# A change to a kernel

A Trainium2 kernel in raw Bass. Each change is traced through the code before it is run; then its result is given, and at the end why.

## The inputs

The reference program's inputs, by name, type and shape:

~~~text
x: float32 [8, 512, 512]
ctx_1024: float32 [8, 77, 512]
L0_xattn_Wq: float32 [512, 512]
L0_xattn_bq: float32 [512]
L0_xattn_Wk: float32 [512, 512]
L0_xattn_bk: float32 [512]
L0_xattn_Wv: float32 [512, 512]
L0_xattn_bv: float32 [512]
L0_xattn_Wo: float32 [512, 512]
L0_xattn_bo: float32 [512]
L0_ffn_ln1_weight: float32 [512]
L0_ffn_ln1_bias: float32 [512]
L0_ffn_ln2_weight: float32 [512]
L0_ffn_ln2_bias: float32 [512]
L0_ffn_qkv_weight: float32 [768, 512]
L0_ffn_proj_weight: float32 [512, 512]
L0_ffn_router_weight: float32 [512, 8]
L0_ffn_moe_w1: float32 [8, 512, 1024]
L0_ffn_moe_w2: float32 [8, 1024, 512]
~~~

## The kernel

This version passes the check below. Parts that the changes do not touch are left out, as marked.

~~~python
from contextlib import ExitStack
import concourse.bass as bass
from concourse import mybir
F32 = mybir.dt.float32
F32R = mybir.dt.float32r
I32 = mybir.dt.int32
F16 = mybir.dt.float16
ALU = mybir.AluOpType
ACT = mybir.ActivationFunctionType
X = mybir.AxisListType.X
P = 128
S = 8
L = 512
D = 512
KT = D // P
H = 16
DH = D // H
SK = 77
NKV = 4
HQ = H // NKV
QKV = D + 2 * NKV * DH
NC = L // P
NT = S * NC
N = S * L
E = 8
# ... lines 26 to 29 left out
NBLK = E * BPE
GB = 2
GPE = BPE // GB
NG = E * GPE
EPS = 1e-5
SCALE = float(DH) ** -0.5
MASKED = -2.0 ** 100
TB = 32
FX = 7
HUGE = -3e38
# ... lines 40 to 46 stand in the diff
    SMALL += _n
CONST_WIDTHS = (("ranks", E), ("number", NT), ("ramp", P))
# ... lines 49 to 53 left out
class At:
    def __init__(self, c, off, period=8):
        self.c, self.off, self.period = c, off, period
        self.s = off % period
        self.chunk = c + off // period
    def count(self, k, i=0):
        if isinstance(self.c, int):
            return k * (self.period * self.c + self.off) + i
        return self.c * (k * self.period) + (k * self.off + i)
    def turns(self, ring, k=16, i=0):
        return (self.c * (k * (self.period // ring))) + (k * (self.off // ring) + i)
    def within(self, n):
        return not isinstance(self.c, int) or 0 <= self.period * self.c + self.off < n
def need(engine, sem, value):
    if not isinstance(value, int) or value > 0:
        engine.wait_ge(sem, value)
def need_apart(engine, *waits):
    waits = [(sem, v if isinstance(v, int) else engine.to_reg(v)) for sem, v in waits]
    if not all(isinstance(v, int) for _, v in waits):
# ... lines 73 to 75 left out
def bc(ap, axis, shape):
    return ap.unsqueeze(axis).to_broadcast(shape)
def build(nc, a, out):
# ... lines 79 to 83 left out
    with whole:
        def sem(name):
            return whole.enter_context(nc.semaphore(name))
        def keeper(stack):
            def sb(name, shape, dt=F32):
                return stack.enter_context(nc.sbuf_tensor(name, shape, dt))
            return sb
        sb = keeper(whole)
        logits = sb("logits", [P, NT, E])
        tops = sb("tops", [P, NT, 8])
        table = sb("small", [P, SMALL])
        small = {name: table[:, start:start + n] for name, (start, n) in SMALL_PLACES.items()}
        small["all"] = table[:, :]
        lasting, passing, scratch = ExitStack(), ExitStack(), ExitStack()
        with lasting:
# ... lines 99 to 106 left out
            with scratch:
                choice = routing_buffers(keeper(scratch))
        main = ExitStack()
        with main:
            build_main(nc, a, x2d, mid, out2d, z2d, small, logits, tops, choice, rows, weights, groups, keeper(main), sem)
        experts = ExitStack()
        with experts:
            build_experts(nc, out2d, z2d, small, rows, weights, groups, keeper(experts), sem)
# ... lines 115 to 129 stand in the diff
def psum_jobs(i):
    tx, tq, tp, tw = tile(i, 1), tile(i, 2), tile(i, LP), tile(i, LP + 1)
    fz, fq, fs, fo, ft, fr = (tile(i, FF + n) for n in range(6))
# ... lines 133 to 139 stand in the diff
             ("lg", fr, 0, 1), ("qkv", fq, 1, 1)]
    jobs += [("z2t", ft, 0, 1), ("pv", tp, 0, 1), ("pj", fo, 0, 1)]
    return [job for job in jobs if job[1] is not None]
def own_bank(kind, t, j):
# ... lines 144 to 147 left out
    if kind in ("pt", "val"):
        return 4 + j % 2
# ... lines 150 to 156 stand in the diff
        for b in banks:
            user[b] = job
    for n in range(8):
        take(("key", n, 0), [KEY_BANKS[n]])
    for i in range(STEPS):
        if i == LATE:
# ... lines 163 to 169 stand in the diff
            else:
                take((kind, t, j), [4 * half + turn[half] % (2 if half == 0 and i >= LATE else 4)])
# ... lines 172 to 179 stand in the diff
    kT = sb("kT", [P, KT, S * SK])
    va = sb("va", [SK, S, H, DH])
    bo = sb("bo", [P, D])
# ... lines 183 to 187 left out
    pT = sb("pT", [SK, 4, 4, P])
# ... lines 189 to 192 left out
    token_sel = sb("token_sel", [TB, P], F32R)
    token_mask = sb("token_mask", [TB, 16 * TB], F32R)
    expo = sb("expo", [P, 2])
    fx = sb("fx", [P, FX, D])
    h1 = sb("h1", [P, 4, ZW])
# ... lines 198 to 221 left out
    rpj = h1[:, :, 0:D]
    rq = fx[:, 0:4, :]
    rqkv = fx[:, 0:6, :].rearrange("p a d -> p (a d)").rearrange("p (k n) -> p k n", k=KT)
# ... lines 225 to 236 stand in the diff
    with main_psum:
        ps = main_psum.enter_context(nc.psum_tensor("main_ps", [P, 8, 512], F32))
        small_in, wv_in, wq_in, wo_in, qkv_in, pj_in, bias_in, tok_in = (
            sem(n) for n in ("small_in", "wv_in", "wq_in", "wo_in", "qkv_in", "pj_in", "bias_in", "tok_in"))
# ... lines 241 to 243 left out
        fx_in = [sem(f"fx_in{n}") for n in range(FX)]
# ... lines 245 to 257 left out
        place, ousted = psum_plan()
# ... lines 259 to 269 left out
        def bank(kind, t, j=0):
            return ps[:, place[kind, t, j], :]
        def bank_free(pe, kind, t, j=0):
# ... lines 273 to 279 left out
        def link(engine, name, counter, instruction):
            counter[0] += 1
            instruction.then_inc(s[name], 1)
            engine.wait_ge(s[name], counter[0])
# ... lines 284 to 291 left out
        def value_rows(b):
            found = []
            for seq in range(S):
                first, end = max(seq * SK, P * b), min((seq + 1) * SK, P * (b + 1))
# ... lines 296 to 298 left out
        def weight_piece(i):
            n = i - 3
            if not 0 <= n < 8:
                return None
# ... lines 303 to 313 stand in the diff
        def _(sp):
            def load_x(t):
                need(sp, s["xt_mm"], t - 2)
# ... lines 317 to 384 left out
        def _(pool):
            linked = [0]
            def power(dst, var, work):
                link(pool, "pool_link", linked, pool.tensor_scalar(work, var, EPS, None, ALU.add))
                return pool.tensor_tensor(dst, work, expo[:, 0:1], ALU.pow)
            def factors(i):
                f = tile(i, FF - 1)
                if f is not None:
# ... lines 393 to 395 left out
                    link(pool, "pool_link", linked, pool.tensor_scalar(wf[:, 1:2], var, EPS, None, ALU.add))
                    need(pool, s["h0_done"], f - 7)
                    pool.tensor_tensor(rf[:, f % 8, :], wf[:, :], expo[:, :], ALU.pow).then_inc(s["rstd_f"], 1)
# ... lines 399 to 410 stand in the diff
                t = tile(i, LP - 1)
                if t is not None:
                    for half in range(2):
                        pool.wait_ge(s["rec_done"], 2 * t + half + 1)
                        shares = pr[:, t % 2, 2 * half:2 * half + 2, :, :].rearrange("p b g k -> p (b g) k")
                        pool.tensor_tensor(shares, shares, bc(rec[:, t % 2, 8 * half:8 * half + 8], 2, [P, 8, SK]),
# ... lines 417 to 426 stand in the diff
                    pool.wait_ge(s["wo_hi"], 1)
                    pool.tensor_tensor(wo[1][:, :, :], ro, wo[0][:, :, :].bitcast(F32), ALU.subtract)\
# ... lines 429 to 436 left out
                if f is not None:
# ... lines 438 to 440 left out
                    shape = [P, NKV, 4, DH]
# ... lines 442 to 446 left out
                if t is not None:
                    pool.wait_ge(bias_in, 32)
                    pool.wait_ge(xc_in[t % 2], 16 * (t // 2 + 1))
                    pool.tensor_tensor(xc[:, t % 2, :], xc[:, t % 2, :], bo[:, :], ALU.add).then_inc(s["bias_x"], 1)
                if i <= FF:
                    factors(i)
                t = tile(i, -1)
# ... lines 454 to 460 stand in the diff
                if f is not None:
# ... lines 462 to 466 left out
                f = tile(i, FF + 5)
# ... lines 468 to 476 stand in the diff
                                            ALU.mult))
                    pool.tensor_scalar(h1[:, f % 4, D:ZW], same[:, :], share[:, 1:2], None, ALU.max)\
# ... lines 479 to 487 left out
                if i == LATE:
# ... lines 489 to 495 stand in the diff
            def norm_x(t):
                act.wait_ge(s["rstd_x"], t + 1)
                act.activation(xa[:, t % 3, :], xa[:, t % 3, :], ACT.Identity, bias=shift_x[:, t % 2:t % 2 + 1],
                               scale=rx[:, t % 2:t % 2 + 1]).then_inc(s["normed_x"], 1)
# ... lines 500 to 520 left out
            for i in range(STEPS):
# ... lines 522 to 584 left out
                if f is not None:
# ... lines 586 to 592 stand in the diff
                f = tile(i, FF + 5)
                if f is not None:
                    act.wait_ge(s["lg_mm"], f + 1)
                    act.activation(logits[:, f, :], bank("lg", f)[:, 0:E], ACT.Copy).then_inc(s["lg_evac"], 1)
                f = tile(i, FF + 1)
                if f is not None:
                    act.wait_ge(s["qkv_mm"], 2 * f + 2)
                    need(act, s["v_spread"], f - 1)
                    act.activation(vn[:, f % 2, :], bank("qkv", f, 1)[:, P:2 * P], ACT.Copy).then_inc(s["v_kept"], 1)
# ... lines 602 to 605 left out
                if f is not None:
                    act.wait_ge(s["z2t_mm"], f + 1)
                    need(act, s["lg_mm"], f)
# ... lines 609 to 615 stand in the diff
                    act.wait_ge(s["gap"], f + 1)
# ... lines 617 to 632 left out
        def _(dve):
            linked = [0]
            def chained(instruction):
                link(dve, "dve_link", linked, instruction)
# ... lines 637 to 639 left out
            def stats_x(t):
# ... lines 641 to 643 left out
                stats(xa[:, t % 3, :], bnx, mvx[:, t % 2, :]).then_inc(s["stat_x"], 1)
# ... lines 645 to 666 stand in the diff
                    chained(dve.scalar_tensor_tensor(equal[:, 0, :], src, tops[:, t, k:k + 1], ranks, ALU.is_equal,
                                                     ALU.mult))
                    chained(dve.tensor_reduce(first[:, k, t:t + 1], equal[:, 0, :], X, ALU.max))
                    chained(dve.tensor_scalar(hot[:, k, t, :], ranks, first[:, k, t:t + 1], None, ALU.is_equal))
                    if k == 0:
                        chained(dve.scalar_tensor_tensor(rest[:, t, :], hot[:, 0, t, :], HUGE, src, ALU.mult, ALU.add))
                dve.tensor_tensor(choice["both"][:, t, :], hot[:, 0, t, :], hot[:, 1, t, :], ALU.add)\
                   .then_inc(s["counted"], 1)
            def find_slots():
                within, wi, ri, row, blk, over, base, block_start = (
# ... lines 677 to 720 left out
            def take_keys(first, end):
                for n in range(first, end):
                    m, h = divmod(n, 2)
# ... lines 724 to 735 stand in the diff
                    half = slice((t % 2) * P, (t % 2 + 1) * P)
                    dve.tensor_tensor(xT[1][:, :, half], parts(bank("xt", t)), xT[0][:, :, half].bitcast(F32),
                                      ALU.subtract).then_inc(s["xt_lo"], 1)
            take_keys(0, 6)
            def norm_z(i):
                f = tile(i, FF - 1)
                if f is not None:
# ... lines 743 to 745 left out
                    dve.tensor_scalar(z, fx[:, f % FX, :], mvf[:, f % 2, 0:1], rf[:, f % 8, 0:1],
                                      ALU.subtract, ALU.mult).then_inc(s["z_done"], 1)
            def stats_f(i):
                f = tile(i, FF - 1)
                if f is not None:
                    dve.wait_ge(fx_in[f % FX], 64 * (f // FX + 1))
                    need(dve, s["shift_f"], f - 1)
                    stats(fx[:, f % FX, :], bnf, mvf[:, f % 2, :]).then_inc(s["stat_f"], 1)
# ... lines 754 to 764 stand in the diff
                    dve.wait_ge(s["pj_mm"], f + 1)
                    dve.tensor_tensor(h1[:, f % 4, 0:D], bank("pj", f), h1[:, f % 4, 0:D], ALU.add)\
                       .then_inc(s["h1_done"], 1)
                    dve.wait_ge(s["h1_done"], f + 1)
                    stats(h1[:, f % 4, 0:D], bnh, mvh[:, f % 2, :]).then_inc(s["stat_h"], 1)
# ... lines 770 to 778 left out
                    dve.tensor_tensor(x2[:, t % 2, :], bank("wo", t), xc[:, t % 2, :], ALU.add)\
# ... lines 780 to 783 left out
                if f is not None:
# ... lines 785 to 790 stand in the diff
                if f is not None:
                    dve.wait_ge(s["o2_mm"], f + 1)
                    need(dve, s["a_lo"], f)
                    dve.transpose(ao, bank("o2", f)).then_inc(s["ao_done"], 1)
# ... lines 795 to 804 left out
                if t is not None:
                    dve.wait_ge(s["s_mm"], t + 1)
                    dve.wait_ge(s["wo_lo"], 1)
                    scores = ps[:, 0:4, 0:4 * SK].rearrange("p b (g k) -> p b g k", g=4)
# ... lines 809 to 817 left out
                                      ALU.subtract).then_inc(s["a_lo"], 1)
# ... lines 819 to 824 stand in the diff
                                             [P, 2, 4, SK]), ALU.add).then_inc(s["shifted"], 1)
                f = tile(i, FF + 4)
                if f is not None:
                    dve.wait_ge(s["rstd_h"], f + 1)
                    dve.wait_ge(s["base_done"], f + 1)
                    dve.tensor_scalar(h1[:, f % 4, 0:D], h1[:, f % 4, 0:D], mvh[:, f % 2, 0:1], rh[:, f % 2:f % 2 + 1],
                                      ALU.subtract, ALU.mult).then_inc(s["z2_done"], 1)
# ... lines 832 to 838 left out
                if f is not None:
# ... lines 840 to 842 left out
                    dve.transpose(hq, parts(bank("qkv", f, 0))).then_inc(s["q_turned"], 1)
                    dve.wait_ge(s["v_kept"], f + 1)
                    for j in range(4):
                        rows = slice(TB * j, TB * (j + 1))
# ... lines 847 to 852 stand in the diff
                    chained(dve.max(tops[:, f, :], logits[:, f, :]))
                    need(dve, s["gap_exp"], f - 1)
# ... lines 855 to 862 stand in the diff
                if i <= FF:
                    norm_z(i)
                t = tile(i, 2)
                if t is not None:
                    need(dve, s["shared"], 2 * (t - 1))
                    for half in range(2):
                        heads = slice(8 * half, 8 * half + 8)
                        dve.wait_ge(s["exp_done"], 2 * t + half + 1)
                        shares = pr[:, t % 2, 2 * half:2 * half + 2, :, :].rearrange("p b g k -> p (b g) k")
                        chained(dve.tensor_reduce(den[:, heads], shares, X, ALU.add))
# ... lines 873 to 879 stand in the diff
        @block.tensor
        def _(pe):
            def transposes(kind, t, src):
                bank_free(pe, kind, t)
# ... lines 884 to 889 stand in the diff
                if a == 0:
                    bank_free(pe, "place", 0)
                pe.wait_ge(s["counted"], batches)
                for f in range(a, b):
                    both = choice["both"][:, f, :]
                    pe.matmul(places, lower_seq, bc(both, 1, [P, NT, E]), start=f == 0, stop=False)
                    if f + 1 < NT:
                        pe.matmul(places[:, f + 1:NT, :], same_seq, bc(both, 1, [P, NT - 1 - f, E]), start=False,
                                  stop=False)
                    last = pe.matmul(places[:, f, :], ahead, both, start=False, stop=f == NT - 1)
                return last
# ... lines 901 to 909 left out
            for i in range(STEPS):
# ... lines 911 to 915 left out
                if tp is not None:
                    for b in range(4):
                        pe.wait_ge(s["shared"], 2 * tp + b // 2 + 1)
                        bank_free(pe, "pt", tp, b)
                        for g in range(4):
                            last = pe.transpose(bank("pt", tp, b)[0:SK, g * P:(g + 1) * P], pr[:, tp % 2, b, g, :],
# ... lines 922 to 926 left out
                if i % 2 == 0 and tq is not None:
                    pe.wait_ge(s["xt_lo"], tq + 2)
                    pe.wait_ge(s["wq_lo"], 1)
                    for j in range(2):
                        bank_free(pe, "q", tq, j)
                        for m in range(2):
                            cols = slice((2 * j + m) * P, (2 * j + m + 1) * P)
# ... lines 934 to 957 stand in the diff
                    pe.wait_ge(s["v_spread"], fo + 1)
                    bank_free(pe, "o2", fo)
                    for g in range(NKV):
                        last = pe.matmul(bank("o2", fo)[:, g * P:(g + 1) * P], p2T[:, g, :],
                                         vbd[:, g, :, :].rearrange("p j d -> p (j d)"), start=True, stop=True)
                    last.then_inc(s["o2_mm"], 1)
# ... lines 964 to 974 left out
                if tq is not None:
# ... lines 976 to 978 left out
                    for g in range(4):
                        for b in range(4):
                            rows = slice(b * DH, (b + 1) * DH)
                            last = pe.matmul(ps[:, b, g * SK:(g + 1) * SK],
                                             qT[rows, g, (tq % 2) * P:(tq % 2 + 1) * P],
                                             kT[rows, g, (tq % S) * SK:(tq % S + 1) * SK], start=True, stop=True)
                    last.then_inc(s["s_mm"], 1)
                if fq is not None:
                    pe.wait_ge(s["piece_lo"], 8)
# ... lines 988 to 994 stand in the diff
                        for n, (l, r) in enumerate(PASSES):
                            last = pe.matmul(bank("qkv", fq, 0), zT[fq % 2][l][:, k, :], wqkv[r][:, k, 0:D],
                                             start=k == 0 and n == 0, stop=k == KT - 1 and n == 2)
# ... lines 998 to 1003 stand in the diff
                            last.then_inc(s["lg_mm"], 1)
                if fq is not None:
                    bank_free(pe, "qkv", fq, 1)
                    split_matmuls(pe, bank("qkv", fq, 1)[:, 0:QKV - D], lambda h, k: zT[fq % 2][h][:, k, :],
                                  lambda h, k: wqkv[h][:, k, D:QKV]).then_inc(s["qkv_mm"], 1)
# ... lines 1009 to 1011 left out
                if tp is not None:
# ... lines 1013 to 1017 left out
                    for g in range(4):
                        for b in range(4):
                            last = pe.matmul(bank("pv", tp)[b * DH:(b + 1) * DH, g * P:(g + 1) * P],
                                             va[:, tp % S, 4 * g + b, :], pT[:, b, g, :], start=True, stop=True)
                    last.then_inc(s["pv_mm"], 1)
                if fo is not None:
                    pe.wait_ge(s["a_lo"], fo + 1)
# ... lines 1025 to 1031 stand in the diff
                pe.wait_ge(s["hots"], b + 1)
                for n in range(BATCH):
                    last = pe.matmul(ps[:, place["table", 0, 0], 0:NBLK], choice["hot_row"][:, b % 2, :, n],
                                     choice["hot_blk"][:, b % 2, :, n], start=b == 0 and n == 0,
                                     stop=b == 2 * NT // BATCH - 1 and n == BATCH - 1)
                last.then_inc(s["tabled"], 1)
# ... lines 1038 to 1052 left out
PER = 2 * GPE
TURN = (2, 3, 1, 4, 0)
def table_col(g, b):
    e, turn = divmod(g.s, GPE)
    at = At(g.c, g.off - turn + TURN[turn], PER)
# ... lines 1058 to 1071 left out
        last = At(c, GPE * p - GPE - 1, PER)
# ... lines 1073 to 1100 left out
def build_experts(nc, out2d, z2d, small, rows_table, weights, groups, sb, sem):
    ident, ln2w, ln2b = small["ident"], small["ln2w"], small["ln2b"]
    w1, w2, load, high, low = (weights[n] for n in ("w1", "w2", "load", "high", "low"))
# ... lines 1104 to 1106 left out
    xg, yk, gl, og = (groups[n] for n in ("xg", "yk", "gl", "og"))
# ... lines 1108 to 1111 left out
    W = GB * P
    with ExitStack() as st:
        pT = st.enter_context(nc.psum_tensor("gather_ps", [P, GB, 512], F32))
        pH = st.enter_context(nc.psum_tensor("hidden_ps", [P, 4, 512], F32))
        pY = st.enter_context(nc.psum_tensor("expert_ps", [P, GB, 512], F32))
        names = ("copied xt_mm share_kept yk_done xt_hi xt_lo gelu h_lo "
                 "summed").split()
        s = {**weights["counts"], **{n: sem("e_" + n) for n in names}}
        scattered = [sem(f"e_scattered{k}") for k in range(GB)]
        gathered = [[sem(f"e_gathered{i}_{k}") for k in range(GB)] for i in range(2)]
# ... lines 1122 to 1205 left out
        def _(dve):
            def step(c, i):
# ... lines 1208 to 1232 left out
                if g.within(NG):
                    for k in range(GB):
                        dve.wait_ge(s["fc2_mm"], g.count(GB, k + 1))
                        need(dve, scattered[k], g.count(16))
                        dve.wait_ge(s["share_kept"], g.count(1, 1))
                        dve.tensor_scalar(og[:, k, :], pY[:, k, :], kept[:, g.s, k:k + 1], None, ALU.mult)\
                           .then_inc(s["summed"], 1)
            dve.memset(pH[:, :, :], 0.0)
            dve.memset(pY[:, :, :], 0.0)
# ... lines 1242 to 1247 stand in the diff
                g = At(c, i - 6, PER)
                if g.within(NG):
                    row = first_row(g)
                    p = g.s // GPE
                    if g.s % GPE == 0:
                        pe.wait_ge(s["w_lo"], c * (2 * CH) + (CH * (g.off // GPE) + 4))
                    pe.wait_ge(s["xt_lo"], g.count(KT, 1))
                    with pe.If(row < N):
                        for q in range(4):
                            need(pe, s["gelu"], g.count(4, q - 3))
                            for f in range(2):
                                cols = slice((2 * q + f) * P, (2 * q + f + 1) * P)
                                for k in range(KT):
                                    if q == 0 and f == 0:
                                        pe.wait_ge(s["xt_lo"], g.count(KT, k + 1))
                                    for n, (l, r) in enumerate(PASSES):
                                        last = pe.matmul(pH[:, q, f * W:(f + 1) * W], w1[p][l][:, k, cols],
# ... lines 1265 to 1283 stand in the diff
                    p = g.s // GPE
                    par = g.s % 2
                    if g.s % GPE == 0:
                        pe.wait_ge(s["w_lo"], c * (2 * CH) + (CH * (g.off // GPE) + CH))
                    pe.wait_ge(s["h_lo"], g.count(4, 4))
                    with pe.If(row < N):
                        for k in range(GB):
                            need(pe, s["summed"], g.count(GB, k - 1))
                            for f in range(FT):
                                for n, (l, r) in enumerate(PASSES):
                                    last = pe.matmul(pY[:, k, :], hT[par][l][:, f, k * P:(k + 1) * P],
# ... lines 1295 to 1305 left out
def constants(np):
# ... lines 1307 to 1309 left out
    allowed = (pos[:TB, None] == pos[None, :TB]) & (seq[None, :TB] <= seq[:TB, None])
    place = block * 4 + pos
    number = seq[:, None] * L + place[:, None] + np.arange(NT)[None, :] * 16 - N // 2
    number = number + (number >= 0)
    return {
# ... lines 1315 to 1320 stand in the diff
            [((seq[:, None] == seq[None, :]) & (place[:, None] < place[None, :])), seq[:, None] == seq[None, :],
             seq[:, None] < seq[None, :]], axis=1).astype(f32),
        "routing_consts": np.concatenate(
            [np.tile(E - np.arange(E), (P, 1)), number,
             np.tile(np.arange(P), (P, 1))], axis=1).astype(f32),
    }
def kernel(**inputs):
# ... lines 1328 to 1332 left out
    nc = bacc.Bacc("TRN2", target_bir_lowering=False, num_devices=1)
    laid = {name: inputs[name] for name in NAMES}
# ... lines 1335 to 1341 stand in the diff
    groups = np.asarray(inputs["L0_ffn_qkv_weight"]).reshape(NKV, HQ + 2, DH, D)
    laid["qkv_rows"] = rows(np.concatenate([groups[:, :HQ].reshape(D, D), groups[:, HQ].reshape(P, D),
# ... lines 1344 to 1355 left out
~~~

## The check

Each version is built for the chip and then run in the instruction-level simulator with its race detector on. The run must end, and the outputs must be finite and agree with the reference within bounds. A version can fail by a data race, a semaphore race, a deadlock, NaN or inf, wrong values, a read of memory that it has not written, or a refusal by the build. The simulator fills memory that was never written with NaN and refuses most reads of bytes that still belong to an earlier tile.

## Change 1, to the kernel above

~~~diff
--- before.py
+++ after.py
@@ -40,7 +40,7 @@
 ZW = D + E
 BATCH = 8
 SMALL_WIDTHS = (("bk", KT), ("bq", KT), ("ln1w", KT), ("ln1b", KT), ("ln2w", KT), ("ln2b", KT), ("wr", KT * E),
-                ("ident", P), ("mask", SK), ("blocks", 4))
+                ("ident", P), ("mask", SK), ("blocks", 4), ("tmask", TB))
 SMALL_PLACES, SMALL = {}, 0
 for _name, _n in SMALL_WIDTHS:
     SMALL_PLACES[_name] = (SMALL, _n)
@@ -115,15 +115,15 @@
 LP = 4
 FF = LP + 10
 STEPS = NT + FF + 6
-EARLY_LOW = FF
+EARLY_LOW = FF + 1
 KEY_BANKS = (6, 7, 0, 1, 2, 3, 4, 5)
 LATE = NT + LP + 2
-FIRST_PIECES = {LATE: (0,), LATE + 2: (1,), LATE + 4: (2,), LATE + 6: (3,), LATE + 8: (4,), LATE + 9: (5,),
-                LATE + 10: (6,), LATE + 11: (7,)}
+FIRST_PIECES = {LATE: (0,), LATE + 2: (1,), LATE + 4: (2,), LATE + 6: (3,), LATE + 7: (4,), LATE + 8: (5,),
+                LATE + 9: (6,), LATE + 10: (7,)}
+LATE_LOW = {LATE + 11: 6, LATE + 12: 7}
 VB = -(-S * SK // P)
-CHOICES = ((STEPS - 10, 0, 9), (STEPS - 8, 9, 18), (STEPS - 6, 18, 27), (STEPS - 2, 27, 31), (STEPS, 31, 32))
-COUNTS = {STEPS - 5: (0, 6, 1), STEPS - 4: (6, 13, 2), STEPS - 3: (13, 21, 3), STEPS - 2: (21, 27, 3),
-          STEPS - 1: (27, 31, 4)}
+CHOICES = {STEPS - 7: (0, 26, 0), STEPS - 6: (0, 26, 1), STEPS - 5: (0, 26, 2), STEPS - 2: (26, 31, None)}
+COUNTS = {STEPS - 4: (0, 9, 1), STEPS - 3: (9, 18, 1), STEPS - 2: (18, 26, 1), STEPS - 1: (26, 31, 2)}
 PASSES = ((0, 0), (0, 1), (1, 0))
 def tile(i, lag):
     return i - lag if 0 <= i - lag < NT else None
@@ -133,7 +133,8 @@
     jobs = [("xt", tx, 0, 1)] + [("pt", tp, j, 0) for j in range(4)] + [("p2t", fo, 0, 0)]
     if i % 2 == 0:
         jobs += [("q", tq, 0, 0), ("q", tq, 1, 0)]
-    jobs += [("zt", fz, 0, 0), ("wo", tw, 0, 1), ("s2", fs, 0, 1), ("o2", fo, 0, 1)]
+    jobs += [("wo", tw, 0, 1), ("zt", fz, 0, 0)] if i == FF + 1 else [("zt", fz, 0, 0), ("wo", tw, 0, 1)]
+    jobs += [("s2", fs, 0, 1), ("o2", fo, 0, 1)]
     if 0 <= i - 2 < VB:
         jobs += [("val", i - 2, 0, 1)]
     jobs += [("s", tq, 0, 0), ("qkv", fq, 0, 1),
@@ -150,7 +151,7 @@
     odd = {"xt": t, "pv": t + LP - 1, "wo": t + LP + 1}[kind] % 2
     return 6 + odd
 def psum_plan():
-    place, ousted, user, turn = {}, {}, [None] * 8, [0, 0]
+    place, ousted, user, turn = {}, {}, [None] * 8, [0, 3]
     def take(job, banks):
         place[job] = banks[0]
         ousted[job] = [user[b] for b in banks if user[b] is not None]
@@ -163,7 +164,7 @@
             take(("place", 0, 0), [3])
             take(("table", 0, 0), [2])
         for kind, t, j, half in psum_jobs(i):
-            if i <= FF and kind != "s":
+            if kind != "s" and (i <= FF or (i == FF + 1 and kind in ("xt", "pt"))):
                 take((kind, t, j), [own_bank(kind, t, j)])
             elif kind == "s":
                 take((kind, t, j), [0, 1, 2, 3])
@@ -172,8 +173,8 @@
                 turn[half] += 1
     return place, ousted
 def build_main(nc, a, x2d, mid, out2d, z2d, small, logits, tops, choice, row_table, weights, groups, sb, sem):
-    ident, ln1w, ln1b, ln2w, ln2b, bq, bk, mask, blocks = (
-        small[n] for n in ("ident", "ln1w", "ln1b", "ln2w", "ln2b", "bq", "bk", "mask", "blocks"))
+    ident, ln1w, ln1b, ln2w, ln2b, bq, bk, mask, blocks, tmask = (
+        small[n] for n in ("ident", "ln1w", "ln1b", "ln2w", "ln2b", "bq", "bk", "mask", "blocks", "tmask"))
     wr = small["wr"].rearrange("p (k e) -> p k e", e=E)
     wq = [sb("wq_hi", [P, KT, D], F32R), sb("wq_lo", [P, KT, D], F32R)]
     wo = [sb("wo_hi", [P, KT, D], F32R), sb("wo_lo", [P, KT, D], F32R)]
@@ -225,12 +226,13 @@
     ro = pr[:, :, :, :, :].rearrange("p a b g k -> p (a b g k)")[:, 0:KT * D].rearrange("p (k n) -> p k n", k=KT)
     bnx, bnf, bnh = sb("bnx", [P, 6]), sb("bnf", [P, 6]), sb("bnh", [P, 6])
     mvx, mvf, mvh = sb("mvx", [P, 2, 2]), sb("mvf", [P, 2, 2]), sb("mvh", [P, 2, 2])
-    wx, wf, wh = sb("wx", [P, 1]), sb("wf", [P, 2]), sb("wh", [P, 1])
+    ones = sb("work", [P, 4])
+    wx, wh, share_sum, expo2 = (ones[:, n:n + 1] for n in range(4))
+    wf = sb("wf", [P, 2])
     rx, shift_x, rf, rh = sb("rx", [P, 2]), sb("shift_x", [P, 2]), sb("rf", [P, 8, 2]), sb("rh", [P, 2])
     shift = sb("shift", [P, 8])
     gap, ex = sb("gap", [P, 2]), sb("ex", [P, 2])
-    share, share_sum, same = sb("share", [P, 2]), sb("share_sum", [P, 1]), sb("same", [P, E])
-    expo2 = sb("expo2", [P, 1])
+    share, same = sb("share", [P, 2]), sb("same", [P, E])
     nm, den, rec = sb("nm", [P, H]), sb("exp_sums", [P, H]), sb("rec", [P, 2, H])
     nm2, den2, rec2 = sb("nm2", [P, 16]), sb("exp_sums2", [P, 16]), sb("rec2", [P, 2, 16])
     main_psum = ExitStack()
@@ -303,11 +305,6 @@
             if n < 4:
                 return n, rqkv[:, n, :], [w[:, n, :] for w in wqkv], qkv_in
             return n, rpj[:, n - 4, :], [w[:, n - 4, :] for w in wpj], pj_in
-        def chosen(i):
-            for n, (at, first_tile, end) in enumerate(CHOICES):
-                if at == i:
-                    return n, first_tile, end
-            return None
         HC = S * SK // 2
         block = main_psum.enter_context(nc.Block())
         @block.sync
@@ -399,12 +396,16 @@
                     pool.wait_ge(s["rstd_f"], f + 1)
                     pool.tensor_scalar(shift[:, f % 8:f % 8 + 1], mvf[:, f % 2, 0:1], rf[:, f % 8, 1:2], -1.0,
                                        ALU.mult, ALU.mult).then_inc(s["shift_f"], 1)
+            def residual(f):
+                pool.wait_ge(s["h1_done"], f + 1)
+                pool.tensor_tensor(fx[:, f % FX, :], fx[:, f % FX, :], h1[:, f % 4, 0:D], ALU.add)\
+                    .then_inc(s["base_done"], 1)
             link(pool, "pool_link", linked, pool.memset(expo[:, :], -0.5))
-            link(pool, "pool_link", linked, pool.memset(expo2[:, :], -1.0))
+            link(pool, "pool_link", linked, pool.memset(expo2, -1.0))
             for t in range(2):
                 pool.wait_ge(s["stat_x"], t + 1)
                 need(pool, s["normed_x"], t - 1)
-                link(pool, "pool_link", linked, power(rx[:, t % 2:t % 2 + 1], mvx[:, t % 2, 1:2], wx[:, :]))
+                link(pool, "pool_link", linked, power(rx[:, t % 2:t % 2 + 1], mvx[:, t % 2, 1:2], wx))
                 pool.tensor_scalar(shift_x[:, t % 2:t % 2 + 1], mvx[:, t % 2, 0:1], rx[:, t % 2:t % 2 + 1], -1.0,
                                    ALU.mult, ALU.mult).then_inc(s["rstd_x"], 1)
             for i in range(STEPS):
@@ -417,10 +418,12 @@
                                            ALU.mult).then_inc(s["shared"], 1)
                 f = tile(i, FF + 4)
                 if f is not None:
+                    if i > LATE:
+                        residual(f)
                     pool.wait_ge(s["stat_h"], f + 1)
-                    power(rh[:, f % 2:f % 2 + 1], mvh[:, f % 2, 1:2], wh[:, :]).then_inc(s["rstd_h"], 1)
-                    pool.tensor_tensor(fx[:, f % FX, :], fx[:, f % FX, :], h1[:, f % 4, 0:D], ALU.add)\
-                        .then_inc(s["base_done"], 1)
+                    power(rh[:, f % 2:f % 2 + 1], mvh[:, f % 2, 1:2], wh).then_inc(s["rstd_h"], 1)
+                    if i <= LATE:
+                        residual(f)
                 if i > LATE:
                     factors(i)
                 if i == 2:
@@ -454,7 +457,7 @@
                 if t is not None and t > 1:
                     pool.wait_ge(s["stat_x"], t + 1)
                     need(pool, s["normed_x"], t - 1)
-                    link(pool, "pool_link", linked, power(rx[:, t % 2:t % 2 + 1], mvx[:, t % 2, 1:2], wx[:, :]))
+                    link(pool, "pool_link", linked, power(rx[:, t % 2:t % 2 + 1], mvx[:, t % 2, 1:2], wx))
                     pool.tensor_scalar(shift_x[:, t % 2:t % 2 + 1], mvx[:, t % 2, 0:1], rx[:, t % 2:t % 2 + 1], -1.0,
                                        ALU.mult, ALU.mult).then_inc(s["rstd_x"], 1)
                 f = tile(i, FF + 2)
@@ -468,9 +471,9 @@
                 if f is not None:
                     pool.wait_ge(s["gap_exp"], f + 1)
                     later = ex[:, f % 2:f % 2 + 1]
-                    link(pool, "pool_link", linked, pool.tensor_scalar(share_sum[:, :], later, 1.0, None, ALU.add))
+                    link(pool, "pool_link", linked, pool.tensor_scalar(share_sum, later, 1.0, None, ALU.add))
                     link(pool, "pool_link", linked,
-                         pool.tensor_tensor(share[:, 0:1], share_sum[:, :], expo2[:, :], ALU.pow))
+                         pool.tensor_tensor(share[:, 0:1], share_sum, expo2, ALU.pow))
                     pool.tensor_tensor(share[:, 1:2], later, share[:, 0:1], ALU.mult)
                     link(pool, "pool_link", linked,
                          pool.tensor_scalar(same[:, :], logits[:, f, :], tops[:, f, 0:1], share[:, 0:1], ALU.is_equal,
@@ -489,7 +492,8 @@
                     pool.wait_ge(s["x2_done"], NT)
                     pool.memset(groups["xg"][:, :, :, :], 0.0).then_inc(s["xg_cleared"], 1)
                 for j in FIRST_PIECES.get(i - 1, ()):
-                    weights["low"](pool, 0, 0, j)
+                    if j < 6:
+                        weights["low"](pool, 0, 0, j)
             pool.wait_ge(s["xg_cleared"], 1)
         @block.scalar
         def _(act):
@@ -586,7 +590,7 @@
                     act.wait_ge(s["ao_done"], f + 1)
                     need(act, s["pj_mm"], f)
                     act.activation(aT[0][:, :, :], parts(ao), ACT.Copy).then_inc(s["a_hi"], 1)
-                if i < FF:
+                if i <= FF:
                     high_halves(i)
                 if i >= FF:
                     exponentials(i)
@@ -609,7 +613,7 @@
                     for k in range(KT):
                         act.activation(y2[:, k, :], bank("z2t", f)[:, k * P:(k + 1) * P], ACT.Identity,
                                        bias=ln2b[:, k:k + 1], scale=ln2w[:, k:k + 1]).then_inc(s["y2_done"], 1)
-                if i >= FF:
+                if i > FF:
                     high_halves(i)
                 f = tile(i, FF + 5)
                 if f is not None:
@@ -645,22 +649,31 @@
             first, equal, hot, rest = (choice[n] for n in ("first", "equal", "hot", "rest"))
             start, width = CONST_PLACES["ranks"]
             ranks = choice["consts"][:, start:start + width]
-            def choose(n, a, b):
+            def choose(a, b, third):
                 shape = [P, b - a, E]
                 ranked = bc(ranks, 1, shape)
                 some = equal[:, 0:b - a, :]
-                dve.wait_ge(s["consts_done"], 1)
-                for k in range(2):
-                    src = (rest if k else logits)[:, a:b, :]
-                    chained(dve.tensor_tensor(some, src, tops[:, a:b, k:k + 1].to_broadcast(shape), ALU.is_equal))
+                left = rest[:, a:b, :]
+                def at_top(k, src):
+                    return dve.tensor_tensor(some, src, tops[:, a:b, k:k + 1].to_broadcast(shape), ALU.is_equal)
+                def lowest(k):
                     chained(dve.tensor_tensor(some, some, ranked, ALU.mult))
                     chained(dve.tensor_reduce(first[:, k, a:b], some, X, ALU.max))
-                    chained(dve.tensor_tensor(hot[:, k, a:b, :], bc(first[:, k, a:b], 2, shape), ranked, ALU.is_equal))
-                    if k == 0:
-                        chained(dve.scalar_tensor_tensor(rest[:, a:b, :], hot[:, 0, a:b, :], HUGE, src, ALU.mult,
-                                                         ALU.add))
-                dve.tensor_tensor(choice["both"][:, a:b, :], hot[:, 0, a:b, :], hot[:, 1, a:b, :], ALU.add)\
-                   .then_inc(s["counted"], 1)
+                def mark(k):
+                    return dve.tensor_tensor(hot[:, k, a:b, :], bc(first[:, k, a:b], 2, shape), ranked, ALU.is_equal)
+                if third in (0, None):
+                    dve.wait_ge(s["consts_done"], 1)
+                    chained(at_top(0, logits[:, a:b, :]))
+                    lowest(0)
+                if third in (1, None):
+                    chained(mark(0))
+                    chained(dve.scalar_tensor_tensor(left, hot[:, 0, a:b, :], HUGE, logits[:, a:b, :], ALU.mult, ALU.add))
+                    chained(at_top(1, left))
+                if third in (2, None):
+                    lowest(1)
+                    chained(mark(1))
+                    dve.tensor_tensor(choice["both"][:, a:b, :], hot[:, 0, a:b, :], hot[:, 1, a:b, :], ALU.add)\
+                       .then_inc(s["counted"], 1)
             def last_tile(t):
                 for k in range(2):
                     src = (rest if k else logits)[:, t, :]
@@ -724,12 +737,13 @@
                     dve.wait_ge(s["key_mm"], n + 1)
                     dve.tensor_scalar(kT[:, m, h * HC:(h + 1) * HC], bank("key", n)[:, 0:HC], bk[:, m:m + 1], None,
                                       ALU.add).then_inc(s["key_done"], 1)
-            def low_halves(i):
+            def low_attended(i):
                 t = tile(i, LP + 1)
                 if t is not None:
                     dve.wait_ge(s["o_hi"], t + 1)
                     dve.tensor_tensor(oT[1][:, :, :], parts(bank("pv", t)), oT[0][:, :, :].bitcast(F32),
                                       ALU.subtract).then_inc(s["o_lo"], 1)
+            def low_normed(i):
                 t = tile(i, 1)
                 if t is not None:
                     dve.wait_ge(s["xt_hi"], t + 1)
@@ -754,11 +768,15 @@
             for i in range(STEPS):
                 if i == 2:
                     take_keys(6, 8)
-                if i == 0 or i > EARLY_LOW:
-                    low_halves(i)
-                batch = chosen(i)
-                if batch is not None:
-                    choose(*batch)
+                if i == 0 or i > EARLY_LOW + 1:
+                    low_attended(i)
+                    low_normed(i)
+                sooner, later = (low_attended, low_normed) if i % 2 == 0 else (low_normed, low_attended)
+                if i in LATE_LOW:
+                    dve.wait_ge(weights["counts"]["w_lo"], LATE_LOW[i])
+                    weights["low"](dve, 0, 0, LATE_LOW[i])
+                if i in CHOICES:
+                    choose(*CHOICES[i])
                 f = tile(i, FF + 4)
                 if f is not None:
                     dve.wait_ge(s["h0_done"], f + 1)
@@ -785,6 +803,8 @@
                     dve.wait_ge(s["s2_mm"], f + 1)
                     scores = bank("s2", f).rearrange("p (b k) -> p b k", b=16)
                     need(dve, s["p2t_mm"], f)
+                    if i <= LATE:
+                        chained(dve.tensor_tensor(scores, scores, bc(tmask, 1, [P, 16, TB]), ALU.add))
                     chained(dve.tensor_reduce(nm2[:, :], scores, X, ALU.max, negate=True))
                     dve.tensor_tensor(p2, scores, bc(nm2[:, :], 2, [P, 16, TB]), ALU.add).then_inc(s["s2_sub"], 1)
                 f = tile(i, FF + 3)
@@ -819,6 +839,8 @@
                 if t is not None:
                     need(dve, s["pt_mm"], 4 * (t - 1))
                     for half in range(2):
+                        if i <= FF and half == (0 if t < S else 1):
+                            sooner(i + 1)
                         dve.tensor_tensor(pr[:, t % 2, 2 * half:2 * half + 2, :, :],
                                           scores[:, 2 * half:2 * half + 2, :, :],
                                           bc(nm[:, 8 * half:8 * half + 8].rearrange("p (b g) -> p b g", b=2), 3,
@@ -847,6 +869,9 @@
                         k_turn = dve.transpose(kbd[rows, :, j, :],
                                                bank("qkv", f, 1)[rows, 0:P].rearrange("p (g d) -> p g d", g=NKV))
                     k_turn.then_inc(s["k_turned"], 1)
+                if i == EARLY_LOW:
+                    low_normed(i + 1)
+                    low_attended(i + 1)
                 f = tile(i, FF + 5)
                 if f is not None:
                     dve.wait_ge(s["lg_evac"], f + 1)
@@ -855,8 +880,10 @@
                     dve.tensor_tensor(gap[:, f % 2:f % 2 + 1], tops[:, f, 1:2], tops[:, f, 0:1], ALU.subtract).then_inc(s["gap"], 1)
                 if i <= LATE:
                     stats_f(i)
-                if i < EARLY_LOW:
-                    low_halves(i + 1)
+                if i <= FF:
+                    if t is None:
+                        sooner(i + 1)
+                    later(i + 1)
                 t = tile(i, -1)
                 if t is not None and 0 < i <= EARLY_LOW:
                     stats_x(t)
@@ -873,7 +900,7 @@
                         dve.reciprocal(rec[:, t % 2, heads], den[:, heads]).then_inc(s["rec_done"], 1)
                 if i > FF:
                     norm_z(i)
-            last_tile(CHOICES[-1][1])
+            last_tile(NT - 1)
             find_slots()
             one_hots()
             write_rows()
@@ -884,6 +911,9 @@
                 for k in range(KT):
                     last = pe.transpose(bank(kind, t)[:, k * P:(k + 1) * P], src[:, k * P:(k + 1) * P], ident)
                 return last
+            def turn_z(f):
+                pe.wait_ge(s["z_done"], f + 1)
+                transposes("zt", f, z).then_inc(s["zt_mm"], 1)
             def count_places(a, b, batches):
                 ahead, same_seq, lower_seq = (choice["orders"][:, m * P:(m + 1) * P] for m in range(3))
                 places = ps[:, place["place", 0, 0], 0:NT * E].rearrange("p (t e) -> p t e", e=E)
@@ -934,24 +964,26 @@
                             last = split_matmuls(pe, bank("q", tq, j)[:, m * 256:(m + 1) * 256],
                                                  lambda h, k: wq[h][:, k, cols], lambda h, k: xT[h][:, k, :])
                         last.then_inc(s["q_mm"], 1)
-                if fz is not None:
-                    pe.wait_ge(s["z_done"], fz + 1)
-                    transposes("zt", fz, z).then_inc(s["zt_mm"], 1)
+                if fz is not None and i != FF + 1:
+                    turn_z(fz)
                 if tw is not None:
                     pe.wait_ge(s["o_lo"], tw + 1)
                     bank_free(pe, "wo", tw)
                     split_matmuls(pe, bank("wo", tw), lambda h, k: oT[h][:, k, :], lambda h, k: wo[h][:, k, :])\
                         .then_inc(s["wo_mm"], 1)
+                if i == FF + 1:
+                    turn_z(fz)
                 if fs is not None:
                     pe.wait_ge(s["q_turned"], fs + 1)
                     pe.wait_ge(s["k_turned"], fs + 1)
                     pe.wait_ge(s["tok_done"], 1)
                     bank_free(pe, "s2", fs)
-                    pe.matmul(bank("s2", fs), token_sel[:, :], token_mask[:, :], start=True, stop=False)
+                    if i > LATE:
+                        pe.matmul(bank("s2", fs), token_sel[:, :], token_mask[:, :], start=True, stop=False)
                     for g in range(NKV):
                         last = pe.matmul(bank("s2", fs)[:, g * P:(g + 1) * P], hq[:, g, :],
                                          kbd[:, g, :, :].rearrange("p j k -> p (j k)"),
-                                         start=False, stop=g == NKV - 1)
+                                         start=i <= LATE, stop=i <= LATE or g == NKV - 1)
                     last.then_inc(s["s2_mm"], 1)
                 if fo is not None:
                     pe.wait_ge(s["p2t_evac"], fo + 1)
@@ -988,7 +1020,6 @@
                     pe.wait_ge(s["z_lo"], fq + 1)
                     bank_free(pe, "qkv", fq, 0)
                 if fr is not None:
-                    pe.wait_ge(s["y2_done"], 4 * fr + 4)
                     bank_free(pe, "lg", fr)
                 for k in range(KT):
                     if fq is not None:
@@ -998,6 +1029,7 @@
                         if k == KT - 1:
                             last.then_inc(s["qkv_mm"], 1)
                     if fr is not None:
+                        pe.wait_ge(s["y2_done"], 4 * fr + k + 1)
                         last = pe.matmul(bank("lg", fr)[:, 0:E], y2[:, k, :], wr[:, k, :], start=k == 0,
                                          stop=k == KT - 1)
                         if k == KT - 1:
@@ -1025,7 +1057,7 @@
                     bank_free(pe, "pj", fo)
                     split_matmuls(pe, bank("pj", fo), lambda h, k: aT[h][:, k, :], lambda h, k: wpj[h][:, k, :])\
                         .then_inc(s["pj_mm"], 1)
-            count_places(NT - 1, NT, len(CHOICES)).then_inc(s["prefixed"], 1)
+            count_places(NT - 1, NT, 3).then_inc(s["prefixed"], 1)
             for old, t_old, j_old in ousted["table", 0, 0]:
                 pe.wait_ge(*read_out[old](t_old, j_old))
             for b in range(2 * NT // BATCH):
@@ -1242,6 +1274,16 @@
             pipeline(dve, step)
         @block.tensor
         def _(pe):
+            def turn_rows(c, i):
+                g = At(c, i - 4, PER)
+                if g.within(NG):
+                    need(pe, s["yk_done"], g.count(KT))
+                    for k in range(GB):
+                        pe.wait_ge(gathered[g.s % 2][k], g.turns(2, 16, 16))
+                        for m in range(KT):
+                            last = pe.transpose(pT[:, k, m * P:(m + 1) * P], xg[:, g.s % 2, k, m * P:(m + 1) * P],
+                                                ident[:, :])
+                    last.then_inc(s["xt_mm"], 1)
             def first_row(g):
                 return pe.value_load(rows_table[0:1, bass.ds(table_col(g, 0), 1)], min_val=0, max_val=2 * N)
             def step(c, i):
@@ -1265,19 +1307,16 @@
                                                          xT[g.s % 2][r][:, k, :], start=k == 0 and n == 0,
                                                          stop=k == KT - 1 and n == 2)
                             last.then_inc(s["fc1_mm"], 1)
+                            if isinstance(c, int) and c == 0 and i == 6 and q == 0:
+                                turn_rows(c, 5)
                     with pe.Else():
+                        if isinstance(c, int) and c == 0 and i == 6:
+                            turn_rows(c, 5)
                         pe.wait_ge(s["xt_lo"], g.count(KT, KT))
                         need(pe, s["gelu"], g.count(4))
                         pe.sem_inc(s["fc1_mm"], 4)
-                g = At(c, i - 4, PER)
-                if g.within(NG):
-                    need(pe, s["yk_done"], g.count(KT))
-                    for k in range(GB):
-                        pe.wait_ge(gathered[g.s % 2][k], g.turns(2, 16, 16))
-                        for m in range(KT):
-                            last = pe.transpose(pT[:, k, m * P:(m + 1) * P], xg[:, g.s % 2, k, m * P:(m + 1) * P],
-                                                ident[:, :])
-                    last.then_inc(s["xt_mm"], 1)
+                if not (isinstance(c, int) and c == 0 and i == 5):
+                    turn_rows(c, i)
                 g = At(c, i - 7, PER)
                 if g.within(NG):
                     row = first_row(g)
@@ -1315,6 +1354,7 @@
         "ident": np.eye(P, dtype=f32),
         "mask": np.where(p[:, None] >= np.arange(SK)[None, :], 0.0, MASKED).astype(f32),
         "blocks": (block[:, None] == np.arange(4)[None, :]).astype(f32),
+        "tmask": np.tile(np.where(allowed, 0.0, MASKED).astype(f32), (4, 1)),
         "token_sel": np.tile(np.eye(TB, dtype=f32), (1, 4)),
         "token_mask": np.tile(np.where(allowed, 0.0, MASKED).astype(f32), (1, 16)),
         "routing_orders": np.concatenate(
@@ -1335,7 +1375,7 @@
     tables = constants(np)
     pieces = {name: np.asarray(inputs[of]).reshape(KT, P).T for name, of in COLUMNS.items()}
     pieces["wr"] = rows(np.asarray(inputs["L0_ffn_router_weight"])).reshape(P, KT * E)
-    pieces.update({name: tables.pop(name) for name in ("ident", "mask", "blocks")})
+    pieces.update({name: tables.pop(name) for name in ("ident", "mask", "blocks", "tmask")})
     laid["small"] = np.concatenate([pieces[name] for name, _ in SMALL_WIDTHS], axis=1)
     laid.update({name: rows(np.asarray(inputs[of])) for name, of in ROWS.items()})
     laid["ctx_columns"] = rows(np.asarray(inputs["ctx_1024"]).reshape(S * SK, D).T)
~~~

### Trace

1. Hunks, in order.
   - `SMALL_WIDTHS` gains `tmask` (32 columns). `EARLY_LOW` becomes 15, and the pieces, `CHOICES` and `COUNTS` get a new schedule, with a new `LATE_LOW`.
   - `psum_jobs` puts `wo` before `zt` at step 15. `psum_plan` starts half 1 at turn 3 and gives `xt`, `pt` their own banks at 15.
   - Buffers: `wx, wh, share_sum, expo2` become columns of `work`.
   - Pool: `residual` is new, and pieces 6 and 7 leave Pool.
   - Act: `high_halves` runs early through step 14.
   - DVE: `choose` is cut in thirds, `low_halves` is split in two and moved, and the `tmask` add and `LATE_LOW` are new.
   - PE: `turn_z`, `s2` start flags, per-k `y2_done`, `turn_rows` deferred. Host tables follow.

2. Constants: NT=32, FF=14, STEPS=52, LATE=38. `CHOICES` falls on 45, 46, 47 and 50; `COUNTS` on 48 to 51; `LATE_LOW` is 49:6, 50:7.

3. Are the chosen tiles ready? DVE writes `tops` for f=i-19 after the choice in a step. Before step 45 the last is f=25, so 0:26 is ready; before step 50 the last is f=30, so 26:31 is ready. Tile 31 comes at step 50 and goes to `last_tile(NT - 1)`.
   `counted` rises at 47, at 50 and in `last_tile`: values 1, 2, 3. The `COUNTS` waits are 1,1,1,2 and the last is 3. The ranges 0-9-18-26-31 plus 31 cover every tile.

4. Does `equal` survive between thirds? Third 0 ends in `lowest(0)`, third 1 reads `first` through `mark(0)`, writes `left`, then `at_top(1, left)`; third 2 multiplies it. Each is `chained`, so a semaphore wait follows each. No other printed writer of `equal` runs in 45 to 47. The allocated width of `equal` is left out; 26 tiles must fit in it, and the printed lines do not contradict that.

5. Pieces 6 and 7. Pool does `j < 6`; piece 5 is queued at 46 and lowered at Pool step 47. DVE at 49 waits `w_lo` for 6, then lowers 6; at 50 it waits for 7. The increments are therefore ordered across the two engines. Pool step 47 needs DVE work only through about that step, so no cycle forms. The body of `weights["low"]` is left out.

6. The moved low halves: is each step served once? Steps 0 to 14 serve i+1 = 1 to 15, step 15 serves 16, and `i > EARLY_LOW + 1` serves 17 on. For i<2, `t is None` calls `sooner` later; otherwise the half test calls it once. Complete.

7. Can `sooner` before a shift deadlock? At i=3, t=1, `low_normed(4)` waits `xt_hi` for tile 3, before the half 0 shift. PE transposes tile 3 at its step 4. Its bank is 6+1, last held by `wo` from step 3 (none yet); in general `wo(i-5)`, read by DVE's x2 add earlier in step i. Step i on PE otherwise needs `s(i-2)` and `pv(i-4)`, neither needing that shift.
   On Act, the high half must precede the exponentials that need `shifted`. Early steps use `if i <= FF: high_halves(i)` ahead of `if i >= FF: exponentials(i)`. The early exponential call and the tile index inside `high_halves` are left out. The change of `<` to `<=` puts step 14 in the order that DVE's step 14, now also ahead of its half 1 shift, requires.

8. Step 14, `low_attended(15)`: tile 10, `pv(10)` in PE step 14, bank 7 after `xt(13)`, whose low half came at DVE step 13. Then `low_normed(15)` needs `xt(14)`, bank 6, ousting `wo(9)`, already added at DVE step 14. At 15, DVE does `low_normed(16)` after both shifts and after the q/k turning, so Act's late `high_halves` has what it needs.

9. Banks at step 15: `xt(14)` 6, `wo(10)` 7, `zt(1)` 0, `qkv` 4 and 5, `pv(11)` 6. `wo(10)` ousts `pv(10)`, whose `o_lo` it already waits for. `pv(11)` ousts `xt(14)`, whose low half is done at DVE step 14. `zt` ousts `s(12)`, shifted at step 14. PE issues `wo` then `turn_z(fz)`, the same order as the plan. At 16, `xt(15)` takes 7 after `wo(10)`; `wo(11)` takes 4 after `qkv(0,0)`, turned at DVE step 15. Later half-1 places are the old ones rotated by two; half 0 moves by four, neutral for both moduli 4 and 2.

10. `s2` through step 38: four matmuls into disjoint 128-column slices, each `start=True`. The Trainium skill (PSUM) says a first matmul clears the bits of the whole bank, not the data; each slice is one matmul, so nothing is lost. After 38 only the selector starts and the four add.
    The mask: row p of `tmask` is p%32, column k%32, which matches `token_sel.T @ token_mask`. The DVE add has one PSUM input and one SBUF input, with fp32 output to PSUM, which the skill's PSUM page permits. It is chained before the reduce, after `s2_mm`; PE leaves the bank until `s2_sub`. PE's `fs` is i-16; the DVE lag line is left out, but it sits between the printed uses in the same step order.

11. Who writes `tmask`? The host concatenates by `SMALL_WIDTHS`, `pieces.update` includes it, and it travels with the table that holds `bk`, read by DVE in `take_keys(0, 6)` before the loop.

12. Small buffers: `power(..., wx)` passes a [P,1] view; distinct columns, all Pool's. `expo2` is memset and linked. Space grows by 128 bytes for `tmask` and falls for three fewer tensors; the total cannot be formed.

13. `residual` waits `h1_done` f+1 itself, so moving it ahead of `stat_h` loses nothing. DVE's overwrite of `h1` still waits `base_done`.

14. Per-k waits: Act increments `y2_done` once per k, so `4 * fr + k + 1` covers block k exactly. The bank wait stays before the first matmul.

15. `turn_rows(0, 5)` is skipped at 5 and run once in either branch at 6. Could that block? Group 1 waits `yk_done` 4 from group 0's evacuation, whose transposes ran at 4. The q=0 matmuls need `xt_lo` of group 0 only; the first `gelu` wait comes at q=3, after `xt_mm` reaches 2. Then `turn_rows(0, 6)` raises it to 3. Order and totals are kept.

16. Weighing: the riskiest new access is the low half waited for ahead of a shift at steps 3 to 14, closed by Act running `high_halves` first under `i <= FF` and by banks 6 and 7 being drained a step earlier. Left-out lines (width of `equal`, the Act order before step 14) keep some doubt. No printed line leads to a failure, so a pass is forecast.

Verdict before the run: it passes the check (chance of passing: 75 in 100).

### Result

The version passed the check.

## Why change 1 passed

A near version failed with a data race:

~~~text
RaceCondition: Single-core race (core 0)
WRITE(xT_lo) without proper synchronization with prior op READ(xT_lo) which is PE instruction #1278, but this WRITE is only synchronized with PE instructions through #1224.
Prior Instruction I-8888 :  PE Matmult out=[dt.float32@main_ps_set+1280:[[4096, 128], [1, 256]]] in=[dt.float32r@xT_lo_set:[[1024, 128], [1, 256]], dt.float32r@wq_hi_set+384:[[2048, 128], [1, 128]]] start_tensor_calc=False stop_tensor_calc=False tile_size=(128, 128) tile_position=(0, 0) 
[cut]
~~~

From that version to this one (the hunks that bear on the fault; 5 others are left out):

~~~diff
--- before.py
+++ after.py
@@ -768,5 +769,5 @@
                 if i == 2:
                     take_keys(6, 8)
-                if i == 0 or i > EARLY_LOW:
+                if i == 0 or i > EARLY_LOW + 1:
                     low_attended(i)
                     low_normed(i)
~~~

The place most easily broken is the handover of the low halves from "one step ahead" to "same step". At step 15 the new block under `if i == EARLY_LOW:` calls `low_normed(i + 1)` and `low_attended(i + 1)`, which serve step 16. The line that keeps this single is `if i == 0 or i > EARLY_LOW + 1:`, so the same-step calls begin at 17.

The near version had `i > EARLY_LOW`, so step 16 was served twice. The second `low_normed(16)` rewrites tile 15's half, columns 128:256 of `xT[1]`. Its wait, `xt_hi` at 16, was already met, and nothing in it waits for the query matmuls.

The message fits. PE step 16 runs the `q` job for tile 14 and reads 256 columns of `xT_lo`. By `psum_plan`, half 0 then stands at turn 1; four `pt` jobs follow, so `q` takes banks 1 and 2. Output offset 1280 is 2*512 + 256, and `wq_hi` offset 384 is column block 3: j=1, m=1. The write is only covered through PE #1224, the read is #1278. The deciding rule, that an overwrite must be ordered after the earlier read, comes from the message; the double service comes from the code.

On a chip. No chip run of this version is shown, and a pass in the simulator leaves that open.

The trace in hindsight. The forecast was right. Step 6 decided it: "step 15 serves 16, and `i > EARLY_LOW + 1` serves 17 on" is exactly the line whose older form raced.

Step 15 is false in "the first `gelu` wait comes at q=3". For group 0, `g.count(4, q - 3)` is 0 at q=3, and `need` emits nothing for 0, so no `gelu` wait occurs there at all; its conclusion stands.

The bank numbers in steps 8 and 9 recount correctly. Steps 4, 7 and 10 rested on left-out lines: the width of `equal`, the tile index in `high_halves`, and the DVE lag of `s2`. The pass settles these for the simulator only.

To carry over. When work is moved one step ahead for some trips of an unrolled loop, list which step serves each index at the handover and check that the last early call and the first same-step call do not serve the same one, since a repeated write meets its old wait at once.
